# A change to a kernel

A Trainium2 kernel in Tile for eight cores. Each change is traced through the code before it is run; then its result is given, and at the end why.

## The inputs

From the reference program:

~~~python
kernel_name = 'mk_conv_preact_d2_conv_nchw96_a0aab5'
~~~

The reference program's inputs, by name, type and shape, before any split over the cores:

~~~text
x: bfloat16 [8, 96, 256, 256]
L0_conv_qkv_w: bfloat16 [288, 96, 1, 1]
L0_conv_qkv_dw_w: bfloat16 [288, 1, 3, 3]
L0_conv_proj_w: bfloat16 [96, 96, 1, 1]
L1_conv_w1: bfloat16 [24, 96]
L1_conv_gamma: bfloat16 [24]
L1_conv_beta: bfloat16 [24]
L1_conv_running_mean: bfloat16 [24]
L1_conv_running_var: bfloat16 [24]
L1_conv_w2: bfloat16 [864, 24]
L1_conv_b2: bfloat16 [864]
L1_conv_bias: bfloat16 [96]
~~~

## The kernel

This version passes the check below. Parts that the changes do not touch are left out, as marked.

~~~python
import ml_dtypes
import numpy as np
import concourse.bass as bass
import concourse.tile as tile
from concourse import mybir
from concourse.libnrt import PhysicalAddress, get_dma_mask_from_physical, logical_to_physical_core_id
BF = mybir.dt.bfloat16
F32 = mybir.dt.float32
ALU = mybir.AluOpType
ACT = mybir.ActivationFunctionType
AX = mybir.AxisListType
B, C, H, W = 8, 96, 256, 256
NC = 8
RB = H // NC
PW = 262
XR = RB + 4
BR, BC = 8, 10
IR, IC = BR + 2, BC + 2
NI, NO = IR * IC, BR * BC
NRB, NJ = RB // BR, 26
NT = 2 * NJ
SZ = 240
def input_shard_spec():
    return {}
def kernel(tc, ins, outs):
    nc = tc.nc
    x, out = ins["x"], outs[0]
    group = [list(range(NC))]
# ... lines 29 to 76 left out
    LATE = (B - 2, B - 1)
    stage = [nc.dram_tensor(f"k_stage{b}", [C, H * W], BF) for b in range(B - len(LATE))]
    stage_q = {b: [nc.dram_tensor(f"k_quarter{b}_{q}", [C, NC * BR * W], BF) for q in range(4)] for b in LATE}
# ... lines 80 to 84 left out
        tc.manual_schedule(engines={mybir.EngineType.PE, mybir.EngineType.DVE, mybir.EngineType.Activation}),
    ):
        clk = {"p": 0.0, "v": 0.0, "a": 0.0, "g": 0.0}
        banks = []
        heavy = []
# ... lines 90 to 92 left out
        slots = []
        def mm_cost(n):
            clk["p"] += max(25.0, 0.51 * n) + 2.0
        def mm_tile(dtype=F32):
            free = banks.pop(0) if len(banks) == 3 else 0.0
            while fill and clk["p"] < free - 60.0:
                fill.pop(0)()
            clk["p"] = max(clk["p"], free)
            if dtype == F32:
                return pb.tile([128, 2, 512], F32, name="mm", tag="mm")
            return pb.tile([128, 2, 1024], BF, name="mmt", tag="mm")
        def vcost(ns, ready=0.0):
            clk["v"] = max(clk["v"], ready) + ns
            return clk["v"]
        owner = [None]
        def runnable(c):
            _, alloc, need = c["q"][0]
            return (need is None or need()) and not (alloc and owner[0] not in (None, c))
        def step_chain(c):
            f, alloc, _ = c["q"].pop(0)
            r = f()
            owner[0] = c if alloc else (None if owner[0] is c else owner[0])
            if r is not None:
                c["t"] = max(c["t"], r)
            if not c["q"]:
                light.remove(c)
        def step():
            c = min((c for c in light if runnable(c)), key=lambda c: c["t"])
            clk["p"] = max(clk["p"], c["t"])
            step_chain(c)
        def drain(q):
            while q:
                if q is light:
                    step()
                else:
                    q.pop(0)()
        ufree = [0.0]
        def tick():
            for c in list(light):
                if clk["p"] >= c["t"] and runnable(c):
                    step_chain(c)
            while heavy and clk["v"] < clk["p"] + 1500.0 and ufree[0] <= clk["p"] + 50.0 and not owner[0]:
                heavy.pop(0)()
        def wait_until(t):
            if callable(t):
                while not t():
                    step()
                return
            while fill and clk["p"] < t:
                fill.pop(0)()
            clk["p"] = max(clk["p"], t)
        def run(gen):
            while True:
                try:
                    wait_until(next(gen))
                except StopIteration as e:
                    return e.value
        def mix(*gens):
            live = [[0.0, g] for g in gens]
            while live:
                ready = [e for e in live if not callable(e[0]) or e[0]()]
                if not ready:
                    step()
                    continue
                e = min(ready, key=lambda e: 0.0 if callable(e[0]) else max(e[0], clk["p"]))
                if not callable(e[0]):
                    wait_until(e[0])
                live.remove(e)
                try:
                    e[0] = next(e[1])
                    live.append(e)
                except StopIteration:
                    pass
        def after_v(ns):
            return vcost(ns) + 150.0
        def after_p(n):
            mm_cost(n)
            return clk["p"] + 250.0
        def evac(o, i, n, add=None, half=False):
            ready = clk["p"] + 120.0
            cv, ca = n / (1.92 if half else 0.96) + 70, n / 1.2 + 55
# ... lines 174 to 185 left out
            return end + 100.0
        def done(end):
            banks.append(end)
            tick()
        I32 = mybir.dt.int32
        def rsqrt_steps(dst, v, shape):
            w = {}
            def a1():
                w["t"] = sp.tile(shape, I32, name="rq_i", tag=f"rqi{shape[1]}")
                w["a"] = sp.tile(shape, F32, name="rq_a", tag=f"rqa{shape[1]}")
                w["y"] = sp.tile(shape, F32, name="rq_y", tag=f"rqy{shape[1]}")
                nc.vector.tensor_scalar(out=w["t"][:], in0=v().bitcast(I32), scalar1=1, scalar2=None, op0=ALU.logical_shift_right)
                nc.vector.tensor_scalar(out=w["y"][:].bitcast(I32), in0=w["t"][:], scalar1=-1.0, scalar2=float(0x5F3759DF),
                                        op0=ALU.mult, op1=ALU.add)
                vcost(150.0)
            def square():
                nc.vector.tensor_tensor(out=w["a"][:], in0=w["y"][:], in1=w["y"][:], op=ALU.mult)
                nc.vector.scalar_tensor_tensor(out=w["a"][:], in0=w["a"][:], scalar=-0.5, in1=v(), op0=ALU.mult, op1=ALU.mult)
                vcost(150.0)
            def update(o):
                nc.vector.scalar_tensor_tensor(out=o(), in0=w["a"][:], scalar=1.5, in1=w["y"][:], op0=ALU.add, op1=ALU.mult)
                vcost(75.0)
            mine = lambda: w["y"][:]
            return [a1, square, lambda: update(mine), square, lambda: update(mine), square, lambda: update(dst)]
        xas = [cp.tile([128, XR, PW], BF, name=f"xa{i}") for i in range(3)]
        def x_load(b, parts=1):
            xa = xas[b % 3]
            st[b]["xa"] = xa
            n = RB // parts
            if 0 < b < 3:
                nc.vector.memset(xa[0:C, :, 1:2], 0.0)
                nc.sync.dma_start(out=xa[96:97, :, :].rearrange("p r w -> p (r w)"), in_=d_rows[bass.ds(pid, 1), :])
            for i in range(parts):
                nc.sync.dma_start(out=xa[0:C, 2 + n * i : 2 + n * i + n, 1:257], in_=x[b, :, bass.ds(pid * RB + n * i, n), :])
            nc.sync.dma_start(out=xa[0:C, 0:2, 1:257], in_=x[b, :, bass.ds((pid * RB + (H - 2)) % H, 2), :])
            nc.sync.dma_start(out=xa[0:C, XR - 2 : XR, 1:257], in_=x[b, :, bass.ds((pid * RB + RB) % H, 2), :])
        st = [dict() for _ in range(B)]
        tb = cp.tile([128, pos], F32, name="tb")
# ... lines 224 to 227 left out
        ys = [cp.tile([128, C, NT], BF, name=f"y{i}") for i in range(2)]
        lflat = ys[0][:].rearrange("p c t -> p (c t)")
        lpos = [0]
        def lview(shape):
            n = int(np.prod(shape[1:]))
            v = lflat[: shape[0], lpos[0] : lpos[0] + n]
            lpos[0] += n + n % 2
            return v.rearrange("p (a b) -> p a b", a=shape[1]) if len(shape) == 3 else v
        def k(name, rows=None):
            p0, r, n = cols[name]
            return tb[: (rows or r), p0 : p0 + n]
        identb = cp.tile([128, 128], BF, name="identb")
        nc.vector.tensor_copy(out=identb[:], in_=k("ident"))
        sbig = cp.tile([128, SZ], BF, name="sbig")
# ... lines 242 to 251 left out
        hmask = cp.tile([128, 2], F32, name="hmask")
# ... lines 253 to 269 left out
        def allgather(dst, src, nm):
            with tc.collective(replica_groups=group, shared_outs=[dst], sems=1, stream=nm) as cc:
                (recv,) = cc.sems
                inc = cc.remote_dma_broadcast_einops(dst, src, remote_sem=recv, repeat="R p f -> S p R f")
                cc.wait_inc(recv, inc, acquire=[dst])
        def group_steps(d, all8, tag):
            def a1():
                s = d["s" + tag] = sp.tile([C, 8], F32, name="gs" + tag)
                nc.vector.tensor_reduce(out=s[:, 0:2], in_=all8.rearrange("p r f -> p f r"), axis=AX.X, op=ALU.add)
                return after_v(90.0)
            def a2():
                pt = d["p" + tag] = ps.tile([128, 512], F32, name="pt", tag="s")
                nc.tensor.matmul(pt[:C, 0:2], lhsT=k("gmat"), rhs=d["s" + tag][:, 0:2], start=True, stop=True)
                return after_p(96)
            def a3():
                s = d["s" + tag]
                nc.vector.tensor_copy(out=s[:, 2:4], in_=d["p" + tag][:C, 0:2])
                nc.vector.tensor_tensor(out=s[:, 5:6], in0=s[:, 2:3], in1=s[:, 2:3], op=ALU.mult)
                vcost(150.0)
            def a4():
                s = d["s" + tag]
                nc.vector.scalar_tensor_tensor(out=s[:, 5:6], in0=s[:, 3:4], scalar=1e-5, in1=s[:, 5:6], op0=ALU.add, op1=ALU.subtract)
                vcost(75.0)
            return [a1, (a2, None), a3, a4] + rsqrt_steps(lambda: d["s" + tag][:, 4:5], lambda: d["s" + tag][:, 5:6], [C, 1])
        def gather(d, key, dst, src, nm):
            d[key] = max(clk["p"], clk["v"]) + 11000.0
            allgather(dst, src, nm)
        def chain(t, steps):
            q = [(f[0], True, f[1]) if isinstance(f, tuple) else (f, False, None) for f in steps]
            light.append({"t": t, "q": q})
        def stat_pieces(bs, src):
            def piece(i):
                nc.vector.bn_stats(out=bs[:, i, :], in_=src(i))
                vcost(605.0)
            return piece
        def stat_end(bs, tag):
            mv = sp.tile([C, 2], F32, name="mv" + tag)
            ms = sp.tile([C, 2], F32, name="ms" + tag)
            nc.vector.bn_aggr(out=mv[:], in_=bs[:].rearrange("p a b -> p (a b)"))
            nc.vector.tensor_copy(out=ms[:, 0:1], in_=mv[:, 0:1])
            nc.vector.tensor_tensor(out=ms[:, 1:2], in0=mv[:, 0:1], in1=mv[:, 0:1], op=ALU.mult)
            nc.vector.tensor_tensor(out=ms[:, 1:2], in0=ms[:, 1:2], in1=mv[:, 1:2], op=ALU.add)
            return ms
        def S1(b):
            d = st[b]
            xa = d["xa"]
            bs = sp.tile([C, 16, 6], F32, name="bsx", bufs=1)
            piece = stat_pieces(bs, lambda i: xa[0:C, 2 + 2 * i : 4 + 2 * i, 1:257])
            def begin():
                nc.vector.memset(xa[0:C, :, 0:1], 0.0)
                nc.vector.memset(xa[0:C, :, 257:PW], 0.0)
                for r0, m in ((0, 0), (XR - 2, 1)):
                    nc.vector.tensor_scalar(out=xa[0:C, r0 : r0 + 2, 1:257], in0=xa[0:C, r0 : r0 + 2, 1:257],
                                            scalar1=hmask[0:C, m : m + 1], scalar2=None, op0=ALU.mult)
            def end():
                ms = stat_end(bs, "x")
                al = sp.tile([C, NC, 2], F32, name="alx")
                d["alx"] = al
                vcost(400.0)
                gather(d, "t1", al[:], ms[:], "ag1")
                if b > 0:
                    fold(b)
            heavy.extend([lambda i=i: piece(i) for i in range(16)])
            heavy.append(end)
            heavy.append(begin)
        wT = cp.tile([C, 3, C], BF, name="wT")
        dwT = cp.tile([128, 3, C], BF, name="dwT")
        nc.vector.memset(dwT[:], 0.0)
        def pool_zero(ap):
            nc.gpsimd.memset(ap.bitcast(F32), 0.0)
        S1(0)
        drain(heavy)
        bias = cp.tile([C, 1], F32, name="bias")
        nc.vector.tensor_copy(out=bias[:], in_=biasb[:])
        vf = cp.tile([24, 4], F32, name="vf")
        nc.vector.tensor_copy(out=vf[:], in_=vecs[:])
        bna = cp.tile([24, 1], F32, name="bna")
        bnc = cp.tile([24, 1], F32, name="bnc")
# ... lines 348 to 355 left out
        T2 = cp.tile([128, C * NO + 48], BF, name="T2")
        nc.vector.memset(T2[:, C * NO :], 0.0)
        zs = [cp.tile([128, NT * C + 32], BF, name=f"z{i}") for i in range(2)]
        xbs = [cp.tile([128, NJ * NI + 8], BF, name=f"xb{i}") for i in range(2)]
# ... lines 360 to 365 left out
        wr = cp.tile([128, 3, C], BF, name="wr")
        wv = cp.tile([128, 9, C], BF, name="wv")
        nw = cp.tile([128, C], BF, name="nw")
        pT = cp.tile([128, C], BF, name="pT")
        d2 = cp.tile([128, C], BF, name="d2")
# ... lines 371 to 373 left out
        clk.update(p=0.0, v=12000.0, a=0.0)
        def transposes(dst, srcs, kk, m):
            pt = mm_tile()
            for i, src in enumerate(srcs):
                nc.tensor.matmul(pt[:m, 0, i * kk : (i + 1) * kk], lhsT=src, rhs=identb[:kk, :kk], start=True, stop=True)
                mm_cost(kk)
            n = len(srcs) * kk
            done(evac(dst, pt[:m, 0, :n].rearrange("p (i k) -> p i k", k=kk), n))
        transposes(dwT[0:9], [dn[:, g, :] for g in range(3)], C, 9)
        def toeplitz(dst, rhs, nch):
            per = 512 // nch
            o = 0
            while o < NO:
                pt = mm_tile()
                n = min(2 * per, NO - o)
                for i in range(n):
                    r, cc = divmod(o + i, BC)
                    s = 96 - (r * IC + cc)
                    nc.tensor.matmul(pt[:, i // per, (i % per) * nch : (i % per + 1) * nch],
                                     lhsT=sbig[:, s : s + 128], rhs=rhs, start=True, stop=True)
                    mm_cost(nch)
                done(evac(dst[:, :, o : o + n].rearrange("p c (b i) -> p b i c", b=2),
                          pt[:, :, : per * nch].rearrange("p b (i c) -> p b i c", c=nch), n * nch))
                o += n
                yield 0.0
        T = cp.tile([128, 3 * C * NO + 48], BF, name="T")
        nc.vector.memset(T[:, 3 * C * NO :], 0.0)
        def build_T():
            for g in range(3):
                run(toeplitz(T[:, g * C * NO : (g + 1) * C * NO].rearrange("p (c o) -> p c o", o=NO), dwT[:, g, :], C))
        build_T()
        transposes(wT[:], [wn[:, g, :] for g in range(3)], C, C)
        projT = cp.tile([48, 2, C], BF, name="projT")
        transposes(projT[:], [pn[:, 48 * g : 48 * g + 48] for g in range(2)], C, 48)
        w1T = cp.tile([C, 24], F32, name="w1T")
        transposes(w1T[:].rearrange("p (o n) -> p o n", o=1), [w1n[:]], 24, C)
        w2T = cp.tile([24, 9, C], BF, name="w2T")
        for t in (0, 5):
            transposes(w2T[:, t : min(t + 5, 9), :], [w2n[:, i, :] for i in range(t, min(t + 5, 9))], C, 24)
        b2T = cp.tile([9, C], F32, name="b2T")
        transposes(b2T[:].rearrange("p (o n) -> p o n", o=1), [b2n[:]], C, 9)
        ones1 = cp.tile([1, 128], BF, name="ones1")
        nc.vector.memset(ones1[:], 1.0)
        dwb = cp.tile([97, 9, C], BF, name="dwb")
# ... lines 418 to 424 left out
        def nxt(lst, key):
            rot[key] += 1
            return lst[rot[key] % len(lst)]
        vT = cp.tile([128, RB + 2, W], BF, name="vT")
        nc.gpsimd.memset(vT[96:128].rearrange("p r w -> p (r w)").bitcast(F32), 0.0)
        Ag = []
        for g in range(2):
            a = cp.tile([48, C], BF, name=f"attn{g}")
            nc.vector.memset(a[:], 0.0)
            Ag.append(a)
        mcol = [cp.tile([C, 97], (F32, BF)[i], name=f"mcol{i}") for i in range(2)]
        for m in mcol:
            nc.vector.memset(m[:], 0.0)
        def fold(b):
            d = st[b]
            def a1():
                s = d["sx"]
                wrf = d["wrf"] = sp.tile([C, 3, C], F32, name="wrf", bufs=1)
                nc.vector.tensor_scalar(out=wrf[:], in0=wT[:], scalar1=s[:, 4:5], scalar2=None, op0=ALU.mult)
                nc.vector.tensor_scalar(out=mcol[0][:, 96:97], in0=s[:, 2:3], scalar1=-1.0, scalar2=None, op0=ALU.mult)
                return after_v(350.0)
            def a2():
                pt = d["pw"] = ps.tile([128, 512], F32, name="pt", tag="s")
                nc.tensor.matmul(pt[:97, : 3 * C], lhsT=mcol[0][:], rhs=d["wrf"][:].rearrange("p g c -> p (g c)"), start=True, stop=True)
                return after_p(960)
            def a3():
                nc.scalar.copy(out=wr[0:C, :, :], in_=d["wrf"][:])
                nc.scalar.copy(out=wr[96:97, :, :], in_=d["pw"][96:97, : 3 * C].rearrange("p (g c) -> p g c", g=3))
                nc.gpsimd.tensor_tensor(out=wv[0:97], in0=dwb[:], in1=wr[0:97, 2:3, :].to_broadcast([97, 9, C]), op=ALU.mult)
                clk["a"] = max(clk["a"], clk["p"] + 100.0) + 600.0
            chain(d["t1"], group_steps(d, d["alx"][:], "x") + [a1, (a2, lambda: b == 0 or st[b - 1].get("halo")), a3])
        def xblocks(xa, rb, by_dve=False):
            xb = nxt(xbs, "xb")
            w = xa[0:97, 1 + BR * rb : 1 + BR * rb + IR, 0:IC]
            src = bass.AP(w.tensor, w.offset, [list(w.ap[0]), [BC, NJ], [PW, IR], [1, IC]])
            free = xfree.pop(0) if len(xfree) == 2 else 0.0
            if by_dve:
                clk["g"] = vcost(1750.0, free)
                nc.vector.tensor_copy(out=xb[0:97, : NJ * NI].rearrange("p (j r c) -> p j r c", r=IR, c=IC), in_=src)
                return xb
            clk["g"] = max(clk["g"], free) + 2750.0
            cp_ = nc.gpsimd.tensor_copy(out=xb[0:97, : NJ * NI].rearrange("p (j r c) -> p j r c", r=IR, c=IC), in_=src)
            if slots:
                job = slots.pop(0)
                if job:
                    with tc.issue_after(cp_.ins):
                        job()
            return xb
        GR = ((0, 10), (10, 10), (20, 6))
        def to_blocks(xa, h, rhss, by_dve=False, ahead=()):
            yl = [nxt(ys, "y") for _ in rhss]
            for rl in range(2):
                xb = ahead[rl] if ahead else xblocks(xa, 2 * h + rl, by_dve)
                yield clk["g"] + 100.0
                for i0, n in GR:
                    t = NJ * rl + i0
                    m = n // 2
                    for y, rhs in zip(yl, rhss):
                        pt = mm_tile()
                        for i in range(n):
                            nc.tensor.matmul(pt[:, i // m, (i % m) * C : (i % m + 1) * C],
                                             lhsT=xb[:, (i0 + i) * NI : (i0 + i) * NI + 128], rhs=rhs, start=True, stop=True)
                            mm_cost(C)
                        done(evac(y[0:NI, :, t : t + n].rearrange("p c (b i) -> p b i c", b=2),
                                  pt[:NI, :, : m * C].rearrange("p b (i c) -> p b i c", c=C), n * C))
                        yield 0.0
                xfree.append(clk["p"] + 100.0)
            return yl
        def conv_blocks(y, Tt, base):
            z = nxt(zs, "z")
            zv = z[0:NO, : NT * C].rearrange("p (t c) -> p t c", c=C)
            for c0 in range(0, C, 16):
                pt = mm_tile()
                for i in range(16):
                    o = base + (c0 + i) * NO
                    nc.tensor.matmul(pt[:, i // 8, (i % 8) * NT : (i % 8 + 1) * NT], lhsT=Tt[:, o : o + 128],
                                     rhs=y[:, c0 + i, :], start=True, stop=True)
                    mm_cost(NT)
                done(evac(zv[:, :, c0 : c0 + 16].rearrange("p t (b i) -> p b i t", b=2),
                          pt[:NO, :, : 8 * NT].rearrange("p b (i t) -> p b i t", t=NT), 16 * NT))
                yield 0.0
            return z
        def from_blocks(z, h, put, rls=(0, 1)):
            for rl in rls:
                rb = 2 * h + rl
                for j0, n in ((0, 9), (9, 9), (18, 8)):
                    wd = n * BC
                    pt = mm_tile(BF)
                    pv = pt[:, 0, : BR * wd].rearrange("p (r w) -> p r w", r=BR)
                    for i in range(n):
                        t = rl * NJ + j0 + i
                        nc.tensor.transpose(pv[:, :, BC * i : BC * (i + 1)], z[:, t * C : t * C + 128], identb[:, :NO])
                        mm_cost(NO)
                    wv = min(wd, W - BC * j0)
                    done(put(rb, BC * j0, wv, pv[:C, :, :wv]))
                    yield 0.0
        def gram(h, za, gsb):
            pg = ps.tile([128, 192], F32, name="pg", tag="g")
            for z in za:
                zv = z[0:NO, : NT * C].rearrange("p (t c) -> p t c", c=C)
                nc.vector.tensor_scalar(out=zv[:, NJ - 1 : NT : NJ, :], in0=zv[:, NJ - 1 : NT : NJ, :],
                                        scalar1=k("cm"), scalar2=None, op0=ALU.mult)
                vcost(180.0)
            def some(g, z, t0):
                for t in range(t0, t0 + 4):
                    nc.tensor.matmul(pg[:, g * C : (g + 1) * C], lhsT=z[:, t * C : t * C + 128], rhs=z[:, t * C : t * C + C],
                                     start=(t == 0), stop=(t == NT - 1))
                    mm_cost(C)
            def end():
                if h == 0:
                    nc.vector.tensor_copy(out=gsb[:], in_=pg[:C, : 2 * C])
                else:
                    nc.vector.tensor_tensor(out=gsb[:], in0=pg[:C, : 2 * C], in1=gsb[:], op=ALU.add)
                vcost(270.0, clk["p"] + 100.0)
            for g, z in enumerate(za):
                fill.extend([lambda g=g, z=z, t0=t0: some(g, z, t0) for t0 in range(0, NT, 4)])
            fill.append(end)
        def S2(b, mid, late):
            d = st[b]
            xa = d["xa"]
            gsb = sp.tile([C, 2 * C], F32, name="gsb", bufs=1)
            qk = [wr[:, 0, :], wr[:, 1, :]]
            y = run(to_blocks(xa, 0, qk))
            za = [run(conv_blocks(y[g], T, g * C * NO)) for g in range(2)]
            gram(0, za, gsb)
            y = run(to_blocks(xa, 1, qk))
            drain(fill)
            za = [run(conv_blocks(y[g], T, g * C * NO)) for g in range(2)]
            drain(heavy)
            gram(1, za, gsb)
            late()
            mid()
            yv = run(to_blocks(xa, 0, [wr[:, 2, :]]))
            yv += run(to_blocks(xa, 1, [wr[:, 2, :]]))
            drain(fill)
            gp = sp.tile([C, 2, 49], F32, name="gp", bufs=1)
            gv = gsb[:].rearrange("p (g c) -> p g c", g=2)
            nc.vector.tensor_copy(out=gp[:, :, 0:48], in_=gv[:, :, 0:48])
            for g in range(2):
                nc.vector.tensor_tensor(out=gv[:, g, :], in0=gv[:, g, :], in1=k("ident", C)[:, :C], op=ALU.mult)
            nc.vector.tensor_reduce(out=gp[:, :, 48:49], in_=gv, axis=AX.X, op=ALU.add)
            vcost(700.0)
            gal = sp.tile([C, NC, 98], F32, name="gal", bufs=1)
            d["gal"] = gal
            gather(d, "t2", gal[:], gp[:].rearrange("p g c -> p (g c)"), "ag2")
            S3a(b)
            return yv
        def V(b, yv):
            d = st[b]
            xa = d["xa"]
            za = []
            for h in range(2):
                za.append((yield from conv_blocks(yv[h], T, 2 * C * NO)))
                d[f"vy{h}"] = True
            pt = mm_tile()
            for t in range(9):
                dy, dx = divmod(t, 3)
                nc.tensor.matmul(pt[:C, 0, :512], lhsT=wv[:, t, :],
                                 rhs=xa[:, dy : dy + RB + 2 : RB + 1, dx : dx + W],
                                 start=(t == 0), stop=(t == 8))
                mm_cost(512)
            d["halo"] = True
            done(evac(vT[0:C, 0 : RB + 2 : RB + 1, :], pt[:C, 0, :512].rearrange("p (a w) -> p a w", a=2), 512))
            yield 0.0
            def put(rb, c0, n, src):
                return evac(vT[0:C, 1 + BR * rb : 1 + BR * rb + BR, c0 : c0 + n], src, n * BR, half=True)
            for h in range(2):
                yield from from_blocks(za[h], h, put)
                d[f"vz{h}"] = True
        def S3a(b):
            d = st[b]
            def a1():
                g2 = sp.tile([C, 98], F32, name="g2", bufs=1)
                nc.vector.tensor_reduce(out=g2[:], in_=d["gal"][:].rearrange("p r f -> p f r"), axis=AX.X, op=ALU.add)
                sm = d["sm"] = sp.tile([C, 16], F32, name="sm")
                nc.vector.tensor_scalar(out=sm[:, 8:10], in0=g2[:, 48:98:49], scalar1=1e-24, scalar2=None, op0=ALU.max)
                d["g2"] = g2
                vcost(1000.0)
            def b1():
                sm, g2 = d["sm"], d["g2"]
                nc.vector.tensor_scalar(out=sm[:, 0:2], in0=sm[:, 10:12], scalar1=0.25, scalar2=None, op0=ALU.mult)
                gs = d["gs"] = sp.tile([C, 2, 48], F32, name="gsc", bufs=1)
                for g in range(2):
                    nc.vector.tensor_scalar(out=gs[:, g, :], in0=g2[:, 49 * g : 49 * g + 48], scalar1=sm[:, 10 + g : 11 + g],
                                            scalar2=None, op0=ALU.mult)
                return after_v(400.0)
            def a2():
                pt = d["ps"] = ps.tile([128, 512], F32, name="pt", tag="s")
                for g in range(2):
                    nc.tensor.matmul(pt[:48, 48 * g : 48 * g + 48], lhsT=d["gs"][:, g, :], rhs=k("sel"), start=True, stop=True)
                return after_p(400)
            def a3():
                sm, pt = d["sm"], d["ps"]
                lg = d["lg"] = sp.tile([48, 2, 48], F32, name="lg", bufs=1)
                for g in range(2):
                    nc.vector.scalar_tensor_tensor(out=lg[:, g, :], in0=pt[:48, 48 * g : 48 * g + 48], scalar=sm[0:48, g : g + 1],
                                                   in1=k("hm"), op0=ALU.mult, op1=ALU.add)
                nc.vector.tensor_reduce(out=sm[0:48, 2:4], in_=lg[:], axis=AX.X, op=ALU.max, negate=True)
                return after_v(500.0)
            def a4():
                sm, lg = d["sm"], d["lg"]
                for g in range(2):
                    nc.scalar.activation(out=lg[:, g, :], in_=lg[:, g, :], func=ACT.Exp, bias=sm[0:48, 2 + g : 3 + g], scale=1.0,
                                         accum_out=sm[0:48, 4 + g : 5 + g])
                clk["a"] = max(clk["a"], clk["p"]) + 400.0
                return clk["a"] + 150.0
            def a5():
                sm, lg = d["sm"], d["lg"]
                nc.vector.reciprocal(out=sm[0:48, 6:8], in_=sm[0:48, 4:6])
                for g in range(2):
                    nc.vector.tensor_scalar(out=Ag[g][:, 48 * g : 48 * g + 48], in0=lg[:, g, :], scalar1=sm[0:48, 6 + g : 7 + g],
                                            scalar2=None, op0=ALU.mult)
                return after_v(400.0)
            def a6():
                pt = d["ps"] = ps.tile([128, 512], F32, name="pt", tag="s")
                for g in range(2):
                    nc.tensor.matmul(pt[:C, :C], lhsT=Ag[g][:], rhs=projT[:, g, :], start=(g == 0), stop=(g == 1))
                return after_p(300)
            def a7():
                nc.vector.tensor_copy(out=pT[0:C, :], in_=d["ps"][:C, :C])
                vcost(170.0)
            def end():
                d["a_done"] = True
            chain(d["t2"], [a1] + rsqrt_steps(lambda: d["sm"][:, 10:12], lambda: d["sm"][:, 8:10], [C, 2])
                  + [b1, (a2, None), a3, a4, a5, (a6, None), a7, end])
        def S3b(b):
            d = st[b]
            last = b == B - 1
            xa = d["xa"]
            vf_ = vT[:].rearrange("p r w -> p (r w)")
            rows = RB + 2
            bs = sp.tile([C, 16, 6], F32, name="bsy", bufs=1)
            piece = stat_pieces(bs, lambda i: xa[0:C, 2 + 2 * i : 4 + 2 * i, 1:257])
            def unit(r0):
                inner = 0 < r0 < rows - 2
                by_act = inner and clk["a"] + 400.0 < clk["v"] and (last or r0 % 4 == 0)
                while owner[0]:
                    step_chain(owner[0])
                pt = ps.tile([128, 1, 512], F32, name="pu", tag="s")
                clk["p"] = max(clk["p"], ufree[0])
                o = xa[0:C, 1 + r0 : 3 + r0, 1:257]
                nc.tensor.matmul(pt[:C, 0, :512], lhsT=pT[:], rhs=vf_[:, r0 * W : (r0 + 2) * W], start=True, stop=not by_act)
                mm_cost(512)
                if by_act:
                    nc.tensor.matmul(pt[:C, 0, :512], lhsT=identb[:, :C], rhs=xa[:, 1 + r0 : 3 + r0, 1:257], start=False, stop=True)
                    mm_cost(512)
                    clk["a"] = max(clk["a"], clk["p"] + 120.0) + 480.0
                    nc.scalar.copy(out=o, in_=pt[:C, 0, :512].rearrange("p (a w) -> p a w", a=2))
                    piece(r0 // 2 - 1)
                    ufree[0] = vcost(605.0, clk["p"] + 120.0) + 100.0
                    return
                ufree[0] = vcost(610.0, clk["p"] + 120.0) + 100.0
                if inner:
                    nc.vector.tensor_tensor(out=xa[0:C, 1 + r0 : 3 + r0, 1:257],
                                            in0=pt[:C, 0, :512].rearrange("p (a w) -> p a w", a=2),
                                            in1=xa[0:C, 1 + r0 : 3 + r0, 1:257], op=ALU.add)
                else:
                    for i in range(2):
                        rr = r0 + i
                        o = xa[0:C, 1 + rr, 1:257]
                        p_ = pt[:C, 0, i * W : (i + 1) * W]
                        if rr in (0, rows - 1):
                            sc = hmask[0:C, 0:1] if rr == 0 else hmask[0:C, 1:2]
                            nc.vector.scalar_tensor_tensor(out=o, in0=p_, scalar=sc, in1=o, op0=ALU.mult, op1=ALU.add)
                        else:
                            nc.vector.tensor_tensor(out=o, in0=p_, in1=o, op=ALU.add)
                if r0 >= 2:
                    piece(r0 // 2 - 1)
            def end():
                ms = stat_end(bs, "y")
                al = sp.tile([C, NC, 2], F32, name="aly")
                d["aly"] = al
                vcost(400.0)
                gather(d, "t3", al[:], ms[:], "ag3")
            heavy.extend([lambda r0=r0: unit(r0) for r0 in range(0, rows, 2)])
            heavy.append(end)
        def S4w(b):
            d = st[b]
            def a1():
                s = d["sy"]
                mean, rs = s[:, 2:3], s[:, 4:5]
                pooled = d["pooled"] = sp.tile([C, 1], F32, name="pooled")
                nc.vector.tensor_scalar(out=pooled[:], in0=s[:, 0:1], scalar1=1.0 / NC, scalar2=mean, op0=ALU.mult, op1=ALU.subtract)
                nc.vector.tensor_tensor(out=pooled[:], in0=pooled[:], in1=rs, op=ALU.mult)
                mb = sp.tile([C, 1], BF, name="mb")
                nc.vector.tensor_copy(out=mb[:], in_=mean)
                cst = d["cst"] = sp.tile([C, 1], F32, name="cst")
                nc.vector.tensor_tensor(out=cst[:], in0=mb[:], in1=bias[:], op=ALU.add)
                nc.vector.tensor_scalar(out=mcol[1][:, 96:97], in0=mb[:], scalar1=-1.0, scalar2=None, op0=ALU.mult)
                dg = d["dg"] = sp.tile([C, C], F32, name="dg", bufs=1)
                nc.vector.tensor_scalar(out=dg[:], in0=k("ident", C)[:, :C], scalar1=rs, scalar2=None, op0=ALU.mult)
                return after_v(600.0)
            def a2():
                pt = d["ph"] = ps.tile([128, 512], F32, name="pt", tag="s")
                nc.tensor.matmul(pt[:24, 0:1], lhsT=w1T[:], rhs=d["pooled"][:], start=True, stop=True)
                nc.tensor.matmul(pt[:97, 8 : 8 + C], lhsT=mcol[1][:], rhs=identb[:C, :C], start=True, stop=True)
                nc.tensor.matmul(pt[:9, 104 : 104 + C], lhsT=k("ones9"), rhs=d["dg"][:], start=True, stop=True)
                return after_p(800)
            def a3():
                pt = d["ph"]
                h1 = d["h1"] = sp.tile([24, 1], F32, name="h1")
                nc.vector.tensor_scalar(out=h1[:], in0=pt[:24, 0:1], scalar1=bna[:], scalar2=bnc[:], op0=ALU.mult, op1=ALU.add)
                nc.vector.tensor_scalar(out=h1[:], in0=h1[:], scalar1=-1.0, scalar2=80.0, op0=ALU.mult, op1=ALU.min)
                nc.vector.tensor_copy(out=nw[96:97, :], in_=pt[96:97, 8 : 8 + C])
                rrow = d["rrow"] = sp.tile([9, C], F32, name="rrow", bufs=1)
                nc.vector.tensor_copy(out=rrow[:], in_=pt[:9, 104 : 104 + C])
                return after_v(500.0)
            def a4():
                d["nw_done"] = True
                nc.scalar.activation(out=d["h1"][:], in_=d["h1"][:], func=ACT.Exp)
                clk["a"] = max(clk["a"], clk["p"]) + 200.0
                return clk["a"] + 150.0
            def a5():
                h1 = d["h1"]
                nc.vector.tensor_scalar(out=h1[:], in0=h1[:], scalar1=1.0, scalar2=None, op0=ALU.add)
                nc.vector.reciprocal(out=h1[:], in_=h1[:])
                hd = d["hd"] = sp.tile([24, 2, 81], BF, name="hd", bufs=1)
                nc.vector.tensor_scalar(out=hd[:, 0, :], in0=k("delta"), scalar1=h1[:], scalar2=None, op0=ALU.mult)
                nc.vector.scalar_tensor_tensor(out=hd[:, 1, :], in0=k("delta"), scalar=h1[:], in1=hd[:, 0, :], op0=ALU.mult, op1=ALU.subtract)
                return after_v(450.0)
            def a6():
                pt = d["ph"] = ps.tile([128, 512], F32, name="pt", tag="s")
                for i in range(18):
                    t = i // 2
                    nc.tensor.matmul(pt[:9, :C], lhsT=d["hd"][:, i % 2, 9 * t : 9 * t + 9], rhs=w2T[:, t, :], start=(i == 0), stop=(i == 17))
                    mm_cost(C)
                return after_p(100)
            def a7():
                df = sp.tile([9, C], F32, name="df", bufs=1)
                nc.vector.tensor_tensor(out=df[:], in0=d["ph"][:9, :C], in1=b2T[:], op=ALU.add)
                nc.vector.tensor_tensor(out=df[:], in0=df[:], in1=d["rrow"][:], op=ALU.mult)
                nc.vector.tensor_tensor(out=d2[0:9, :], in0=df[:], in1=k("ctr"), op=ALU.add)
                vcost(500.0)
            def end():
                d["w_done"] = True
            chain(d["t3"], group_steps(d, d["aly"][:], "y") + [a1, (a2, None), a3, a4, a5, (a6, None), a7, end])
        def image(xa):
            return xa[0:C].rearrange("p r w -> p (r w)")[:, : RB * W].rearrange("p (r w) -> p r w", w=W)
        def S4(b, beside, cc=None):
            d = st[b]
            xa = d["xa"]
            oi = image(xa)
            T2v = T2[:, : C * NO].rearrange("p (c o) -> p c o", o=NO)
            def put(rb, c0, n, src):
                return evac(oi[:, BR * rb : BR * rb + BR, c0 : c0 + n], src, n * BR, add=d["cst"][:], half=True)
            def have(e, key):
                return lambda: e is None or bool(e.get(key))
            if b == B - 1:
                ahead = [xblocks(xa, rl) for rl in range(2)]
                yield have(d, "nw_done")
                ya = yield from to_blocks(xa, 0, [nw[:]], ahead=ahead)
                yield have(d, "w_done")
                yield from toeplitz(T2v, d2[:], C)
                d["T2"] = True
                z = yield from conv_blocks(ya[0], T2, 0)
                for rl in range(2):
                    yield from from_blocks(z, 0, put, (rl,))
                    send_quarter(cc, b, rl)
                    d["q0"] = True
                yield have(d, "z1")
                for rl in range(2):
                    yield from from_blocks(d["z1"], 1, put, (rl,))
                    send_quarter(cc, b, 2 + rl)
                return
            else:
                yield have(d, "nw_done")
                yield have(beside, "vy0")
                ya = yield from to_blocks(xa, 0, [nw[:]])
                yield have(d, "w_done")
                yield from toeplitz(T2v, d2[:], C)
                yield have(beside, "vy1")
                ya += yield from to_blocks(xa, 1, [nw[:]])
            yield have(beside, "vz0")
            if cc is not None:
                for h in range(2):
                    z = yield from conv_blocks(ya[h], T2, 0)
                    for rl in range(2):
                        yield from from_blocks(z, h, put, (rl,))
                        send_quarter(cc, b, 2 * h + rl)
                    yield have(beside, "vz1")
                return
            z = yield from conv_blocks(ya[0], T2, 0)
            yield have(beside, "vz1")
            z2 = yield from conv_blocks(ya[1], T2, 0)
            yield from from_blocks(z, 0, put)
            yield from from_blocks(z2, 1, put)
            send(b)
        def S4_rest(b):
            d = st[b]
            yield lambda: bool(d.get("T2"))
            ya = yield from to_blocks(d["xa"], 1, [nw[:]], True)
            yield lambda: bool(d.get("q0"))
            d["z1"] = yield from conv_blocks(ya[0], T2, 0)
        BW = RB * W
        def phys(logical):
            return int(logical_to_physical_core_id(logical))
        def collect(b, cc, r):
            (recv,) = cc.sems
            for arm in tc.SwitchCoreId([mybir.EngineType.Pool], n=128):
                if arm.logical % NC == 0:
                    if r == 1:
                        cc.wait_inc(recv, arrivals(arm), acquire=[stage[b][:, :]])
                    sl = slice(r * BW, (r + 1) * BW)
                    nc.gpsimd.dma_start(out=out[b].rearrange("c h w -> c (h w)")[:, sl], in_=stage[b][:, sl])
        def arrivals(arm):
            return sum(bin(get_dma_mask_from_physical(phys(arm.logical - arm.logical % NC + i), arm.pa.phys)).count("1")
                       for i in range(1, NC))
        def to_rank0(cc, arm, dst, src, recv):
            p = phys(arm.logical - arm.logical % NC)
            pa = PhysicalAddress.from_phys(p, node_id=arm.node_id_4)
            cc.remote_dma(dst, src, remote_sem=recv, pid=pa.pnc, routing_id=pa.rid,
                          dma_engine_mask=get_dma_mask_from_physical(arm.pa.phys, p))
        def send(b):
            im = image(st[b]["xa"])
            with tc.collective(replica_groups=group, shared_outs=[stage[b][:, :]], sems=1, stream="send",
                               alternate_barrier_sems=True) as cc:
                (recv,) = cc.sems
                for arm in tc.SwitchCoreId([mybir.EngineType.Pool], n=128):
                    r = arm.logical % NC
                    if r == 0:
                        cc.wait_entry_barrier(synchronizes=[stage[b][:, :]])
                        nc.gpsimd.dma_start(out=out[b, :, 0:RB, :], in_=im)
                    else:
                        to_rank0(cc, arm, stage[b][:, r * BW : (r + 1) * BW], im.rearrange("p r w -> p (r w)"), recv)
            slots.extend([None] * 5)
            slots.extend([lambda r=r: collect(b, cc, r) for r in range(1, NC)])
        QW = BR * W
        def places(b, q):
            if b == B - 1 and q < 3:
                flat = lambda t: t[0:C].rearrange("p r w -> p (r w)")
                if q == 0:
                    return [(T[0:C, : 7 * QW], 1, 8)]
                if q == 1:
                    return [(T[0:C, 7 * QW : 11 * QW], 1, 5), (flat(xas[(b + 1) % 3])[:, : 3 * QW], 5, 8)]
                return [(flat(vT)[:, : 4 * QW], 1, 5), (flat(xas[(b + 2) % 3])[:, : 3 * QW], 5, 8)]
            return [(stage_q[b][q][:, QW:], 1, 8)]
        def landing(b):
            return [ap for q in range(4) for ap, _, _ in places(b, q)]
        def send_quarter(cc, b, q):
            im = image(st[b]["xa"])[:, BR * q : BR * q + BR, :]
            for arm in tc.SwitchCoreId([mybir.EngineType.Pool], n=128):
                r = arm.logical % NC
                if r == 0:
                    if q == 0:
                        cc.wait_entry_barrier(synchronizes=landing(b))
                    nc.gpsimd.dma_start(out=out[b, :, BR * q : BR * q + BR, :], in_=im)
                else:
                    for ap, r0, r1 in places(b, q):
                        if r0 <= r < r1:
                            to_rank0(cc, arm, ap[:, (r - r0) * QW : (r - r0 + 1) * QW], im.rearrange("p r w -> p (r w)"), cc.sems[q])
            if b == B - 1:
                for i in {0: (), 1: (0,), 2: (1,), 3: (2, 3)}[q]:
                    collect_quarter(cc, b, i)
            else:
                if q == 3:
                    collect_quarter(cc, b, 0)
                    slots.extend([lambda i=i: collect_quarter(cc, b, i) for i in range(1, 4)])
        def collect_quarter(cc, b, q):
            for arm in tc.SwitchCoreId([mybir.EngineType.Pool], n=128):
                if arm.logical % NC == 0:
                    cc.wait_inc(cc.sems[q], arrivals(arm), acquire=[ap for ap, _, _ in places(b, q)])
                    for ap, r0, r1 in places(b, q):
                        nc.gpsimd.dma_start(
                            out=out[b].rearrange("c (r h) w -> c r (h w)", r=NC)[:, r0:r1, QW * q : QW * q + QW],
                            in_=ap.rearrange("c (r n) -> c r n", n=QW))
        fold(0)
        drain(light)
        clk.update(p=0.0, v=0.0, a=0.0, g=0.0)
        for i in range(B + 1):
            more = i + 1 < B
            if more:
                x_load(i + 1)
            if i >= 1:
                S3b(i - 1)
            streams = []
            if i < B:
                yv = S2(i, (lambda: S1(i + 1)) if more else (lambda: None), (lambda: S4w(i - 1)) if i else (lambda: None))
                streams.append(V(i, yv))
            else:
                drain(heavy)
                seen = cp.tile([C, 2], F32, name="seen")
                gate = nc.gpsimd.tensor_copy(out=seen[:], in_=st[i - 1]["aly"][:, 0, :])
                with tc.issue_after(gate.ins):
                    while slots:
                        job = slots.pop(0)
                        if job:
                            job()
                S4w(i - 1)
            beside = st[i] if i < B else None
            if i - 1 in LATE:
                if i == B:
                    streams.append(S4_rest(i - 1))
                with tc.collective(replica_groups=group, shared_outs=landing(i - 1), sems=4, stream=f"late{i}") as cc:
                    mix(*streams, S4(i - 1, beside, cc))
            elif i >= 1:
                mix(*streams, S4(i - 1, beside))
            else:
                mix(*streams)
            drain(heavy)
            drain(light)
~~~

## The check

Each version is built for the chip and then run in the instruction-level simulator with its race detector on. The run must end, and the outputs must be finite and agree with the reference within bounds. A version can fail by a data race, a semaphore race, a deadlock, NaN or inf, wrong values, a read of memory that it has not written, or a refusal by the build. The simulator fills memory that was never written with NaN and refuses most reads of bytes that still belong to an earlier tile. Tile gives a tile its slot at its first write; tiles of one tag take their slots in the order in which the code first writes them, while other ready work may be reordered; a deadlock over slots is found when the kernel is built.

## Change 1, to the kernel above

~~~diff
--- before.py
+++ after.py
@@ -649,7 +649,6 @@
                   + [b1, (a2, None), a3, a4, a5, (a6, None), a7, end])
         def S3b(b):
             d = st[b]
-            last = b == B - 1
             xa = d["xa"]
             vf_ = vT[:].rearrange("p r w -> p (r w)")
             rows = RB + 2
@@ -657,7 +656,7 @@
             piece = stat_pieces(bs, lambda i: xa[0:C, 2 + 2 * i : 4 + 2 * i, 1:257])
             def unit(r0):
                 inner = 0 < r0 < rows - 2
-                by_act = inner and clk["a"] + 400.0 < clk["v"] and (last or r0 % 4 == 0)
+                by_act = inner and clk["a"] + 400.0 < clk["v"] and r0 % 4 == 0
                 while owner[0]:
                     step_chain(owner[0])
                 pt = ps.tile([128, 1, 512], F32, name="pu", tag="s")
@@ -698,6 +697,44 @@
                 gather(d, "t3", al[:], ms[:], "ag3")
             heavy.extend([lambda r0=r0: unit(r0) for r0 in range(0, rows, 2)])
             heavy.append(end)
+        def S3b_last(b):
+            d = st[b]
+            yield lambda: bool(d.get("a_done") and st[b - 1].get("tb"))
+            xa = d["xa"]
+            bs = sp.tile([C, 16, 6], F32, name="bsy", bufs=1)
+            piece = stat_pieces(bs, lambda i: xa[0:C, 2 + 2 * i : 4 + 2 * i, 1:257])
+            for i in range(0, 16, 2):
+                pt = mm_tile()
+                for j in (0, 1):
+                    r = 2 * (i + j)
+                    nc.tensor.matmul(pt[:C, j, :], lhsT=pT[:], rhs=vT[:, 1 + r : 3 + r, :].rearrange("p r w -> p (r w)"), start=True, stop=False)
+                    nc.tensor.matmul(pt[:C, j, :], lhsT=identb[:, :C], rhs=xa[:, 2 + r : 4 + r, 1:257], start=False, stop=True)
+                    mm_cost(1024)
+                clk["a"] = max(clk["a"], clk["p"] + 120.0) + 930.0
+                nc.scalar.copy(out=xa[0:C, 2 + 2 * i : 6 + 2 * i, 1:257].rearrange("p (j a) w -> p j a w", j=2),
+                               in_=pt[:C].rearrange("p j (a w) -> p j a w", a=2))
+                done(clk["a"] + 100.0)
+                if i == 4:
+                    pt = mm_tile()
+                    nc.tensor.matmul(pt[:C, 0, :], lhsT=pT[:], rhs=vT[:, 0 : RB + 2 : RB + 1, :], start=True, stop=True)
+                    mm_cost(512)
+                    for m, rr in ((0, 1), (1, RB + 2)):
+                        o = xa[0:C, rr, 1:257]
+                        nc.vector.scalar_tensor_tensor(out=o, in0=pt[:C, 0, m * W : (m + 1) * W], scalar=hmask[0:C, m : m + 1],
+                                                       in1=o, op0=ALU.mult, op1=ALU.add)
+                    done(vcost(700.0, clk["p"] + 120.0) + 100.0)
+                for j in (0, 1):
+                    piece(i + j)
+                yield 0.0
+            ms = stat_end(bs, "y")
+            al = sp.tile([C, NC, 2], F32, name="aly")
+            d["aly"] = al
+            vcost(400.0)
+            gather(d, "t3", al[:], ms[:], "ag3")
+            seen = cp.tile([C, 2], F32, name="seen")
+            d["gate"] = nc.gpsimd.tensor_copy(out=seen[:], in_=al[:, 0, :])
+            S4w(b)
+            d["s3b"] = True
         def S4w(b):
             d = st[b]
             def a1():
@@ -760,7 +797,7 @@
             chain(d["t3"], group_steps(d, d["aly"][:], "y") + [a1, (a2, None), a3, a4, a5, (a6, None), a7, end])
         def image(xa):
             return xa[0:C].rearrange("p r w -> p (r w)")[:, : RB * W].rearrange("p (r w) -> p r w", w=W)
-        def S4(b, beside, cc=None):
+        def S4(b, beside):
             d = st[b]
             xa = d["xa"]
             oi = image(xa)
@@ -770,9 +807,13 @@
             def have(e, key):
                 return lambda: e is None or bool(e.get(key))
             if b == B - 1:
+                before = st[b - 1]
                 ahead = [xblocks(xa, rl) for rl in range(2)]
+                cc = late(b)
+                yield have(before, "c0")
                 yield have(d, "nw_done")
                 ya = yield from to_blocks(xa, 0, [nw[:]], ahead=ahead)
+                yield have(before, "c1")
                 yield have(d, "w_done")
                 yield from toeplitz(T2v, d2[:], C)
                 d["T2"] = True
@@ -795,13 +836,17 @@
                 yield have(beside, "vy1")
                 ya += yield from to_blocks(xa, 1, [nw[:]])
             yield have(beside, "vz0")
-            if cc is not None:
+            d["tb"] = True
+            if b in LATE:
+                cc = late(b)
+                yield have(beside, "s3b")
                 for h in range(2):
                     z = yield from conv_blocks(ya[h], T2, 0)
+                    d[f"c{h}"] = True
                     for rl in range(2):
                         yield from from_blocks(z, h, put, (rl,))
                         send_quarter(cc, b, 2 * h + rl)
-                    yield have(beside, "vz1")
+                d["out"] = True
                 return
             z = yield from conv_blocks(ya[0], T2, 0)
             yield have(beside, "vz1")
@@ -813,7 +858,7 @@
             d = st[b]
             yield lambda: bool(d.get("T2"))
             ya = yield from to_blocks(d["xa"], 1, [nw[:]], True)
-            yield lambda: bool(d.get("q0"))
+            yield lambda: bool(d.get("q0") and st[b - 1].get("out"))
             d["z1"] = yield from conv_blocks(ya[0], T2, 0)
         BW = RB * W
         def phys(logical):
@@ -856,33 +901,36 @@
                     return [(T[0:C, : 7 * QW], 1, 8)]
                 if q == 1:
                     return [(T[0:C, 7 * QW : 11 * QW], 1, 5), (flat(xas[(b + 1) % 3])[:, : 3 * QW], 5, 8)]
-                return [(flat(vT)[:, : 4 * QW], 1, 5), (flat(xas[(b + 2) % 3])[:, : 3 * QW], 5, 8)]
+                return [(flat(vT)[:, : 4 * QW], 1, 5), (flat(xas[(b + 1) % 3])[:, 3 * QW : 4 * QW], 5, 6),
+                        (stage_q[b][q][:, 6 * QW : 8 * QW], 6, 8)]
             return [(stage_q[b][q][:, QW:], 1, 8)]
         def landing(b):
             return [ap for q in range(4) for ap, _, _ in places(b, q)]
+        def sem_of(cc, q):
+            return cc.sems[min(q, len(cc.sems) - 1)]
         def send_quarter(cc, b, q):
             im = image(st[b]["xa"])[:, BR * q : BR * q + BR, :]
             for arm in tc.SwitchCoreId([mybir.EngineType.Pool], n=128):
                 r = arm.logical % NC
                 if r == 0:
-                    if q == 0:
-                        cc.wait_entry_barrier(synchronizes=landing(b))
                     nc.gpsimd.dma_start(out=out[b, :, BR * q : BR * q + BR, :], in_=im)
                 else:
                     for ap, r0, r1 in places(b, q):
                         if r0 <= r < r1:
-                            to_rank0(cc, arm, ap[:, (r - r0) * QW : (r - r0 + 1) * QW], im.rearrange("p r w -> p (r w)"), cc.sems[q])
+                            to_rank0(cc, arm, ap[:, (r - r0) * QW : (r - r0 + 1) * QW], im.rearrange("p r w -> p (r w)"), sem_of(cc, q))
             if b == B - 1:
                 for i in {0: (), 1: (0,), 2: (1,), 3: (2, 3)}[q]:
                     collect_quarter(cc, b, i)
             else:
-                if q == 3:
-                    collect_quarter(cc, b, 0)
-                    slots.extend([lambda i=i: collect_quarter(cc, b, i) for i in range(1, 4)])
+                with tc.issue_after(st[B - 1]["gate"].ins):
+                    for i in {0: (), 1: (0,), 2: (1,), 3: (2, 3)}[q]:
+                        collect_quarter(cc, b, i)
         def collect_quarter(cc, b, q):
             for arm in tc.SwitchCoreId([mybir.EngineType.Pool], n=128):
                 if arm.logical % NC == 0:
-                    cc.wait_inc(cc.sems[q], arrivals(arm), acquire=[ap for ap, _, _ in places(b, q)])
+                    qs = [i for i in range(4) if min(i, len(cc.sems) - 1) == min(q, len(cc.sems) - 1)]
+                    if q == qs[0]:
+                        cc.wait_inc(sem_of(cc, q), len(qs) * arrivals(arm), acquire=[ap for i in qs for ap, _, _ in places(b, i)])
                     for ap, r0, r1 in places(b, q):
                         nc.gpsimd.dma_start(
                             out=out[b].rearrange("c (r h) w -> c r (h w)", r=NC)[:, r0:r1, QW * q : QW * q + QW],
@@ -890,35 +938,26 @@
         fold(0)
         drain(light)
         clk.update(p=0.0, v=0.0, a=0.0, g=0.0)
-        for i in range(B + 1):
+        def late(b):
+            with tc.collective(replica_groups=group, shared_outs=landing(b), sems=4 if b == B - 1 else 3, stream=f"late{b}") as cc:
+                cc.wait_entry_barrier(synchronizes=landing(b))
+            return cc
+        def last_two(b, yv):
+            yield from V(b, yv)
+            yield from S3b_last(b)
+            yield from S4(b, None)
+        for i in range(B):
             more = i + 1 < B
             if more:
                 x_load(i + 1)
             if i >= 1:
                 S3b(i - 1)
-            streams = []
-            if i < B:
-                yv = S2(i, (lambda: S1(i + 1)) if more else (lambda: None), (lambda: S4w(i - 1)) if i else (lambda: None))
-                streams.append(V(i, yv))
+            yv = S2(i, (lambda: S1(i + 1)) if more else (lambda: None), (lambda: S4w(i - 1)) if i else (lambda: None))
+            if not more:
+                mix(last_two(i, yv), S4(i - 1, st[i]), S4_rest(i))
+            elif i >= 1:
+                mix(V(i, yv), S4(i - 1, st[i]))
             else:
-                drain(heavy)
-                seen = cp.tile([C, 2], F32, name="seen")
-                gate = nc.gpsimd.tensor_copy(out=seen[:], in_=st[i - 1]["aly"][:, 0, :])
-                with tc.issue_after(gate.ins):
-                    while slots:
-                        job = slots.pop(0)
-                        if job:
-                            job()
-                S4w(i - 1)
-            beside = st[i] if i < B else None
-            if i - 1 in LATE:
-                if i == B:
-                    streams.append(S4_rest(i - 1))
-                with tc.collective(replica_groups=group, shared_outs=landing(i - 1), sems=4, stream=f"late{i}") as cc:
-                    mix(*streams, S4(i - 1, beside, cc))
-            elif i >= 1:
-                mix(*streams, S4(i - 1, beside))
-            else:
-                mix(*streams)
+                mix(V(i, yv))
             drain(heavy)
             drain(light)
~~~

### Trace

**Step 1. The hunks in order.**
- `S3b`: `last` goes; `by_act` now needs `r0 % 4 == 0`. Tag "s" is untouched.
- New `S3b_last`: uses `mm_tile` (two PSUM banks) instead of tag "s"; reads `pT`, `vT`, `xa`; writes `xa` by ScalarE; makes `bsy`, `aly`, `seen`; calls `S4w`.
- `S4`: parameter `cc` goes; `late(b)` supplies it; new flags `tb`, `c0`, `c1`, `out`, `s3b`.
- `S4_rest`: also waits for image 6's `out`.
- `places`: quarter 2 of image 7 moves from `xas[(b + 2) % 3]` to `xas[(b + 1) % 3]` plus `stage_q`.
- `sem_of`, `send_quarter`, `collect_quarter`: three semaphores for image 6; the entry wait leaves the rank 0 arm.
- Main loop: eight trips; the last mixes three streams. The final drain of `slots` goes.

**Step 2. Rows of `S3b_last`.** Do the new units cover the rows of the old loop? That loop paired vT row v with xa row v+1.
- i=0: r=0 and 2, so vT 1:3 and 3:5 go with xa 2:4 and 4:6; the copy writes xa 2:6.
- i=8: r=16 and 18; xa 18:22.
- i=14: r=28 and 30; vT 29:33, xa 30:34.
- Edges: `vT[:, 0 : RB + 2 : RB + 1, :]` is rows 0 and 33; targets are xa rows 1 and 34 with `hmask` 0 and 1, as in `unit`.

All 34 rows are written once, and `piece(i + j)` reads rows 2+2(i+j), after their copy. The rows agree.

**Step 3. PSUM in `S3b_last`.** Index j picks a 512-float half, which is one bank, so each start/stop pair stays within its own bank. The Trainium skill's page on PSUM limits a matmul output to one bank; 512 columns fit exactly. The ScalarE copy reads both banks in one instruction, which the advanced-details page permits on trn2. Its output is bf16 in SBUF, so the 4-byte rule for PSUM writes does not apply. Each `mm_tile` has one `done`, including the extra tile at i=4, so `banks` stays balanced.

**Step 4. Are `pT` and `vT` written before `S3b_last` reads them?** It yields on `d.get("a_done") and st[b - 1].get("tb")`. `a_done` follows `a7`, which writes `pT`; `last_two` exhausts `V` first, so every vT row is emitted. S3b(6), the older reader of vT, was drained by `drain(heavy)` inside S2(7). The order of emission is right.

**Step 5. Can the mix starve?** `step()` on an empty `light` would raise. S4(6) needs `nw_done` and `w_done` (its S4w chain is in `light`), and `vy0`, `vy1`, `vz0` from V(7). It sets `tb` and waits for `s3b`. S3b_last needs `a_done` (chain S3a) and `tb`; it sets `s3b`. S4(7) waits for `c0`, which S4(6) can now reach, then `nw_done`, `c1`, `w_done`. S4_rest needs `T2`, then `q0` and `out`; S4(7) needs `z1`. The flags form no cycle.

**Step 6. Two-buffer rotations.**
- `ys`: yv0, yv1 of image 7 take slots A, B; image 6's two halves take A after `vy0`, B after `vy1`. Image 7's first half takes A after `c0`, its second B after `T2`, hence after `c1`.
- `zs`: V takes A, B; image 6's h0 takes A, h1 takes B. Image 7's first conv takes A after `c1`, by when h0's `from_blocks` are emitted. `z1` takes B after `out`.
- `T2`: rewritten only after `c1`.
- `nw`, `d2`: S4w(7) is queued after `tb`, by when image 6's `to_blocks` and `toeplitz` are emitted.

Each overwrite follows its last old reader in emission.

**Step 7. `cst`: does image 7's version collide?** S4w(7) writes a new `cst` while `put` of image 6 still reads the old one. With one slot this would be a cycle on VectorE, whose order is manual. The count of pool `sp` is in left-out lines. Many `sp` tiles pass `bufs=1` explicitly, `dg` beside `cst` among them, which suggests but does not prove a larger default. The explicit single-slot tiles of S4w(6) (`dg`, `rrow`, `hd`, `df`) are finished by `w_done`. `cst` stays an open risk.

**Step 8. Is a collect lost with the final drain of `slots`?** `send(5)` runs in trip 6 and adds 5+7=12 entries. Trip 7 pops one per GpSimd `xblocks`: S2(7) has four `to_blocks` calls, 8 pops; S4(6) has two, 4 pops. That is 12, so the list is empty before `ahead`. Image 6 no longer adds to `slots`. No collect is lost.

**Step 9. Landing places of image 7.** QW=2048. `(7+1) % 3` is 2, the buffer of image 5; image 6 is in 0 and image 7 in 1. The old second choice would have been buffer 0, which is now still live, so the move is needed. Quarter 1 takes 0 to 6144 for ranks 5 to 7, quarter 2 takes 6144 to 8192 for rank 5; a row of xa has 36*262=9432 elements. `stage_q` 6*QW to 8*QW serves ranks 6 and 7. T takes 11*2048=22528 of 23088. Nothing overlaps. `late(7)` is emitted after V(7) and S3b_last, the last local readers of T and vT, and image 5's sends read buffer 2 earlier.

**Step 10. Semaphore counts.** Image 7 has four: `qs=[q]`, one arrivals count each. Image 6 has three: quarters 2 and 3 both raise semaphore 2. `collect_quarter(2)` waits for 2*arrivals and acquires both landings; it is emitted after send 3; quarter 3 then adds no wait. Only the full total meets the wait, so no partial set of increments can pass it.

**Step 11. Entry wait and GpSimd order.** The removed rank 0 wait is replaced by one on every core in `late`, synchronising the same landings before any send. Emission is late(6), the ag3 gather, `gate`, `ahead`, late(7), then image 6's sends. Could rank 0's collect block its peers? Collects of image 6 are put behind `gate`, hence behind ag3, and their sends rest on conv work that PE runs after S3b_last. Peers need only late(7)'s ready signals, whose conditions are met by then. No cross-core cycle appears.

`cc.remote_dma` is now called after the `with` closes. `send` already leaves `collect` to call `cc.wait_inc` after its own close, but a remote DMA there is new; the Trainium skill does not say whether it is allowed.

**Step 12. Weighing.** Printed lines show no certain fault. Open risks are the slot count behind `cst`, and `remote_dma` on a closed collective; both rest on unseen parts. The riskiest new access is image 7's remote writes into T, vT and buffer 2 while image 6 is unfinished; `cc.wait_entry_barrier(synchronizes=landing(b))`, emitted after the last local readers, closes it. The forecast is a pass.

Verdict before the run: it passes the check (chance of passing: 73 in 100).

### Result

The version passed the check.

## Why change 1 passed

A near version failed with a data race:

~~~text
concourse.bass_interp.WorkerRaceCondition: Worker process crashed during simulation: 1 (exit code 1)
Worker 1 raised bass_rust.RaceCondition: Multi-core race on xa0_110: prior op issued by core 0, current op issued by core 5 (detected on core 0)
WRITE(xa0_110) without proper synchronization with prior op READ(xa0_110) that updates DMASW0_88 to 112, but this WRITE only waited on DMASW0_88 >= 96. The prior op is SDMA packets on SWDGE queue 0 (qPoolDynamic) engines 0,1,2,3,4,5,6,7,8,9,10,11,12,13,14,15 (#48 on engine 0).
[cut]
~~~

From that version to this one:

~~~diff
--- before.py
+++ after.py
@@ -902,5 +902,6 @@
                 if q == 1:
                     return [(T[0:C, 7 * QW : 11 * QW], 1, 5), (flat(xas[(b + 1) % 3])[:, : 3 * QW], 5, 8)]
-                return [(flat(vT)[:, : 4 * QW], 1, 5), (flat(xas[(b + 2) % 3])[:, : 3 * QW], 5, 8)]
+                return [(flat(vT)[:, : 4 * QW], 1, 5), (flat(xas[(b + 1) % 3])[:, 3 * QW : 4 * QW], 5, 6),
+                        (stage_q[b][q][:, 6 * QW : 8 * QW], 6, 8)]
             return [(stage_q[b][q][:, QW:], 1, 8)]
         def landing(b):
~~~

It could most easily have broken in image 7's landing places. `late(7)` now runs before image 6 is sent. When `S3b_last` ends, `last_two` goes straight on to `ahead` and `cc = late(b)`; image 6 waits for `s3b` and only then converts and sends its quarters from its own buffer, `xas[6 % 3]`, buffer 0.

So `cc.wait_entry_barrier(synchronizes=landing(b))` can cover only reads emitted before it. The near version gave quarter 2 `xas[(b + 2) % 3]`, (7+2) % 3 = 0. Its message names core 5 writing `xa0_110`, having waited for `DMASW0_88 >= 96` where core 0's read brings it to 112. The message names only the queue, but by the printed lines that read is one of image 6's rank 0 output DMAs, `in_=im`: the only other GpSimd DMA that reads buffer 0 after the barrier is image 7's own collect, which waits for core 5's write.

The passing version uses `xas[(b + 1) % 3]`, buffer 2, columns `3 * QW : 4 * QW`, for rank 5, beside quarter 1's first three pieces, and `stage_q` for ranks 6 and 7. Buffer 2 held image 5, whose sends were emitted a trip earlier, so the barrier covers them. In the original kernel image 6's sends were emitted in trip 7, before trip 8 with image 7's barrier, so buffer 0 was free.

The rule, from code and message: an entry wait made as soon as its collective opens, as in `late`, protects only accesses already emitted.

The trace in hindsight. Step 9 decided it: buffer 0 "is now still live", and the move to buffer 2 keeps the remote writes off it. Step 11 supplies the order, `late(7)` before image 6's sends. Recounted: 12 slot entries against 8 + 4 pops, 22528 of 23088 columns in T, and 8192 of 9432 in buffer 2 all hold.

Step 7 rested on left-out lines (the default slot count of `sp`), and step 11 left open `remote_dma` after its collective closes. The pass settles both for the builder and the simulator only; the chip is not run. Step 11's question about the collect has a firmer answer: `cc.wait_inc` holds no engine by default; in the collects it is the output DMAs that read the landings which wait. Those are issued on GpSimd, and a DMA's semaphore wait is made by the sequencer that issues it, so the step's argument about the order behind `gate` is still needed.

To carry over. When a change moves a collective's entry wait earlier, list every buffer in `landing` and check that no local access to its old contents, output DMAs included, is emitted after the wait; a buffer that was free at the old place may still hold an unsent image.
